# Recombination of the two matmul products moved from a ScalarE seed in PSUM to two VectorE steps, with the TensorE unit order and warm-up rearranged

A Trainium2 kernel in raw Bass, reviewed for correctness before it was run.

## The reference

~~~python
import numpy as np
import jax
import jax.numpy as jnp
def _softmax(x, axis=-1):
    return jax.nn.softmax(x, axis=axis)
def _gelu(x):
    return jax.nn.gelu(x, approximate=True)
def _silu(x):
    return jax.nn.silu(x)
def _sigmoid(x):
    return jax.nn.sigmoid(x)
def _layernorm(x, axis=-1, eps=1e-05):
    m = jnp.mean(x, axis=axis, keepdims=True)
    v = jnp.var(x, axis=axis, keepdims=True)
    return (x - m) / jnp.sqrt(v + eps)
def _scatter_add(tgt, idx, src, axis=0):
    return tgt.at[idx].add(src)
def _segment_sum(src, seg, n):
    return jax.ops.segment_sum(src, seg, n)
kernel_name = 'mk_cond_resid_d1_seqx_r2_a8e0ed'
def setup_inputs(seed: int=0):
    np.random.seed(seed)
    _w = jnp.asarray
    def _rec_inputs():
        import jax
        import jax.numpy as jnp
        _rk = jax.random.key(seed)
        x = -0.0001546 + 1 * jax.random.normal(jax.random.fold_in(_rk, 1), (8, 512, 512), jnp.float32)
        _lenS = 512 - jax.random.randint(jax.random.fold_in(_rk, 7), (8,), 0, max(1, 512 // 4) + 1, jnp.int32)
        _lenS2 = 512 - jax.random.randint(jax.random.fold_in(_rk, 8), (8,), 0, max(1, 512 // 4) + 1, jnp.int32)
        itok_B_1_98 = jax.random.randint(jax.random.fold_in(_rk, 11), (8,), 1, 99, jnp.int32)
        return (x, itok_B_1_98)
    x, itok_B_1_98 = _rec_inputs()
    def _L0_cond_setup():
        import jax, jax.numpy as jnp
        import numpy as np
        B = 128
        D = 512
        K = 100
        key = jax.random.key(seed)
        kx, kt, ks = jax.random.split(key, 3)
        x = jax.random.normal(kx, (B, D, D), dtype=jnp.float32)
        T = jax.random.normal(kt, (K, D, D), dtype=jnp.float32)
        fwd_steps = jax.random.randint(ks, (B,), 1, K + 1, dtype=jnp.int64)
        return {'x': x, 'fwd_steps': fwd_steps, 'T': T}
    _L0_cond_all = _L0_cond_setup()
    _L0_cond_in = {k: v for k, v in _L0_cond_all.items() if k in ('T',)}
    del _L0_cond_all
    return {'x': x, 'itok_B_1_98': itok_B_1_98, 'L0_cond_T': _L0_cond_in['T']}
def reference(x, itok_B_1_98, L0_cond_T):
    import jax
    import jax.numpy as jnp
    def _L0_cond_ref(x, fwd_steps, T):
        import jax, jax.numpy as jnp
        import numpy as np
        B = 128
        D = 512
        K = 100
        Tb = T[fwd_steps - 1]
        return jnp.einsum('bij,bjk->bik', Tb, x)
    x = x + _L0_cond_ref(x, itok_B_1_98, L0_cond_T)
    return x
_drawn_inputs = setup_inputs
def setup_inputs(seed=0):
    import zlib
    import numpy as np
    out = dict(_drawn_inputs(seed))
    spreads = {}
    factors = {}
    for name, (base, spread) in spreads.items():
        noise = np.random.default_rng([zlib.crc32(name.encode()), seed]).standard_normal(out[name].shape)
        drawn = base * np.exp(spread * noise) if base else spread * noise
        out[name] = jnp.asarray(drawn.astype(out[name].dtype))
    for name, factor in factors.items():
        out[name] = (out[name] * factor).astype(out[name].dtype)
    return out
~~~

## The kernel before

This version passed the check below.

~~~python
import concourse.bass as bass
from concourse import mybir
from contextlib import ExitStack
def cond_resid(nc, x, itok, T, out):
    fp32 = mybir.dt.float32
    fp32r = mybir.dt.float32r
    ALU = mybir.AluOpType
    COPY = mybir.ActivationFunctionType.Copy
    B, D, _ = x.shape
    K = T.shape[0]
    P = 128
    N = D // P
    Q = 32
    G = P // Q
    UNITS = B * N
    PAIRS = UNITS // 2
    X_SLOTS, T_SLOTS, X_SETS, T_SETS, OUT_SLOTS = 4, 2, 3, 4, 2
    RADIX = 4096.0
    LEAN = 1.0 - 0.5 / RADIX
    WARM = 6
    x_part = x.rearrange("b (g u c) k -> b g c u k", g=G, c=Q)
    out_part = out.rearrange("b (g u c) k -> b g c u k", g=G, c=Q)
    T_part = T.rearrange("t (m n q) (g c) -> t g q m n c", n=N, q=Q, g=G)
    itok_row = itok.rearrange("(a b) -> a b", a=1)
    ctx = ExitStack()
    with ctx:
        sb = lambda name, shape, dt: ctx.enter_context(nc.sbuf_tensor(name, shape, dt))
        ps = lambda name, shape: ctx.enter_context(nc.psum_tensor(name, shape, fp32))
        sem = lambda name: ctx.enter_context(nc.semaphore(name))
        x_sb = [sb(f"x_sb{s}", [P, N, D], fp32) for s in range(X_SLOTS)]
        first_T = sb("first_T", [P, G, P], fp32)
        T_sb = [sb(f"T_sb{s}", [P, G, N, P], fp32) for s in range(T_SLOTS)]
        xH = [sb(f"xH{s}", [P, N, D], fp32r) for s in range(X_SETS)]
        xL = [sb(f"xL{s}", [P, N, D], fp32r) for s in range(X_SETS)]
        xD = [sb(f"xD{s}", [P, N, D], fp32r) for s in range(X_SETS)]
        TH_r = [sb(f"TH_r{s}", [P, 2, N, P], fp32r) for s in range(T_SETS)]
        TL = [sb(f"TL{s}", [P, 2, N, P], fp32r) for s in range(T_SETS)]
        TD_r = [sb(f"TD_r{s}", [P, 2, N, P], fp32r) for s in range(T_SETS)]
        out_sb = [sb(f"out_sb{s}", [P, N, D], fp32) for s in range(OUT_SLOTS)]
        eye = sb("eye", [P, P], fp32)
        turned = ps("turned", [P, 2, N, P])
        xH_copy = ps("xH_copy", [P, 2, D])
        same = [ps(f"same{i}", [P, D]) for i in range(2)]
        diff = [ps(f"diff{i}", [P, D]) for i in range(2)]
        eye_step = sem("eye_step")
        x_loaded = [sem(f"x_loaded{s}") for s in range(X_SLOTS)]
        first_T_loaded = sem("first_T_loaded")
        T_loaded = [sem(f"T_loaded{s}") for s in range(T_SLOTS)]
        turned_ready = sem("turned_ready")
        TH_ready = sem("TH_ready")
        TL_ready = sem("TL_ready")
        TD_ready = sem("TD_ready")
        xH_ready = sem("xH_ready")
        xH_copied = sem("xH_copied")
        first_xL_ready = [sem(f"first_xL_ready{n}") for n in range(N)]
        xL_ready = sem("xL_ready")
        xD_ready = sem("xD_ready")
        same_ready = sem("same_ready")
        seeded = sem("seeded")
        diff_ready = sem("diff_ready")
        sum_ready = sem("sum_ready")
        stored = [sem(f"stored{s}") for s in range(OUT_SLOTS)]
        last_stored = sem("last_stored")
        block = ctx.enter_context(nc.Block())
        def T_pairs(k):
            return [p for p in ([1, 2] if k == 0 else [k + 2]) if p < PAIRS]
        def x_halves(k):
            return [h for h in ([2, 3] if k == 0 else [k + 3]) if h < 2 * B]
        def half(tiles, h):
            return tiles[h // 2 % X_SETS][:, 2 * (h % 2):2 * (h % 2) + 2]
        def load_x(eng, b, g):
            s = b % X_SLOTS
            eng.dma_start(x_sb[s][g * Q:(g + 1) * Q], x_part[b, g]).then_inc(x_loaded[s], 16)
        def store(eng, b, g, tiles, done):
            eng.dma_start(out_part[b, g, :, tiles], out_sb[b % OUT_SLOTS][g * Q:(g + 1) * Q, tiles]).then_inc(done, 16)
        @block.sync
        def _(sp):
            def matrix(b):
                t = sp.value_load(itok_row[0:1, bass.ds(b, 1)]) - 1
                t = t + (t < 0) * K
                t = t * (t > 0)
                t = t + (t > K - 1) * (K - 1 - t)
                return sp.snap(t, min_val=0, max_val=K - 1)
            def load_T(t, b, g):
                sp.dma_start(T_sb[b % T_SLOTS][g * Q:(g + 1) * Q],
                             T_part[bass.ds(t, 1), g].rearrange("a q m n c -> (a q) m n c")
                             ).then_inc(T_loaded[b % T_SLOTS], 16)
            t = matrix(0)
            for g in range(G):
                sp.dma_start(first_T[g * Q:(g + 1) * Q],
                             T_part[bass.ds(t, 1), g, :, :, 0].rearrange("a q m c -> (a q) m c")
                             ).then_inc(first_T_loaded, 16)
            for g in range(G):
                load_T(t, 0, g)
            for g in range(G):
                load_x(sp, 1, g)
            t = matrix(1)
            for g in range(G):
                load_T(t, 1, g)
            for b in range(2, X_SLOTS):
                for g in range(G):
                    load_x(sp, b, g)
            for b in range(B):
                if b + T_SLOTS < B:
                    t = matrix(b + T_SLOTS)
                    sp.wait_ge(turned_ready, (b + 1) * N)
                    for g in range(G):
                        load_T(t, b + T_SLOTS, g)
                if b < B - 1:
                    sp.wait_ge(sum_ready, (b + 1) * N)
                    for g in range(G):
                        store(sp, b, g, slice(0, N), stored[b % OUT_SLOTS])
                    if b + X_SLOTS < B:
                        for g in range(G):
                            load_x(sp, b + X_SLOTS, g)
            sp.wait_ge(sum_ready, UNITS - 1)
            for g in range(G):
                store(sp, B - 1, g, slice(0, N - 1), last_stored)
            sp.wait_ge(sum_ready, UNITS)
            for g in range(G // 2):
                store(sp, B - 1, g, slice(N - 1, N), last_stored)
            sp.wait_ge(last_stored, 16 * 2 * G)
            for s in range(OUT_SLOTS):
                sp.wait_ge(stored[s], 16 * G * ((B - 2 - s) // OUT_SLOTS + 1))
        @block.scalar
        def _(act):
            def cut_x(b, u):
                act.wait_ge(x_loaded[b % X_SLOTS], 16 * G)
                nc.scalar.activation(xH[0][:, u], x_sb[0][:, u], COPY, scale=LEAN).then_inc(xH_ready, 1)
            def cut_x_half(h):
                b = h // 2
                act.wait_ge(x_loaded[b % X_SLOTS], 16 * G * (b // X_SLOTS + 1))
                if b >= X_SETS:
                    act.wait_ge(same_ready, (b - X_SETS + 1) * N)
                i = 2 * (h % 2)
                nc.scalar.activation(half(xH, h), x_sb[b % X_SLOTS][:, i:i + 2], COPY, scale=LEAN).then_inc(xH_ready, 2)
            def copy_xH_half(h):
                act.wait_ge(xH_ready, 2 * h + 2)
                if h > 2:
                    act.wait_ge(xD_ready, 2 * h)
                nc.scalar.activation(xH_copy[:], half(xH, h).bitcast(fp32), COPY).then_inc(xH_copied, 2)
            def cut_T(U):
                act.wait_ge(turned_ready, U + 1)
                nc.scalar.activation(TH_r[U // 2][:, U % 2], turned[:, U % 2], COPY, scale=LEAN / RADIX).then_inc(TH_ready, 1)
            def cut_T_pair(p):
                act.wait_ge(turned_ready, 2 * p + 2)
                if p >= T_SETS:
                    act.wait_ge(same_ready, 2 * (p - T_SETS) + 2)
                    act.wait_ge(TD_ready, 2 * (p - T_SETS) + 2)
                nc.scalar.activation(TH_r[p % T_SETS][:], turned[:], COPY, scale=LEAN / RADIX).then_inc(TH_ready, 2)
            def seed(U):
                act.wait_ge(same_ready, U + 1)
                if U >= 2:
                    act.wait_ge(sum_ready, U - 1)
                nc.scalar.activation(diff[U % 2][:], same[U % 2][:], COPY, scale=-(RADIX + 1.0)).then_inc(seeded, 1)
            for g in range(G):
                load_x(act, 0, g)
            cut_x(0, 0)
            cut_x(0, 1)
            cut_T(0)
            cut_x(0, 2)
            cut_x(0, 3)
            cut_T(1)
            for k in range(PAIRS):
                seed(2 * k)
                for p in T_pairs(k)[:1]:
                    cut_T_pair(p)
                for h in x_halves(k)[:1]:
                    cut_x_half(h)
                seed(2 * k + 1)
                for h in x_halves(k)[:1]:
                    copy_xH_half(h)
                for p in T_pairs(k)[1:]:
                    cut_T_pair(p)
                for h in x_halves(k)[1:]:
                    cut_x_half(h)
                    copy_xH_half(h)
            act.wait_ge(sum_ready, UNITS)
            for g in range(G // 2, G):
                store(act, B - 1, g, slice(N - 1, N), last_stored)
        @block.gpsimd
        def _(pool):
            nc.gpsimd.memset(eye[:], 0.0).then_inc(eye_step, 1)
            pool.wait_ge(eye_step, 1)
            nc.gpsimd.affine_select(out=eye[:], in_=eye[:], compare_op=ALU.not_equal, fill=1.0,
                                    base=0, pattern=[[-1, P]], channel_multiplier=1).then_inc(eye_step, 1)
            def first_xL(u):
                pool.wait_ge(xH_ready, u + 1)
                nc.gpsimd.tensor_tensor(xL[0][:, u], x_sb[0][:, u], xH[0][:, u].bitcast(fp32), ALU.subtract
                                        ).then_inc(first_xL_ready[u], 1)
            def cut_x_half(h):
                b, i = h // 2, 2 * (h % 2)
                pool.wait_ge(xH_ready, 2 * h + 2)
                nc.gpsimd.tensor_tensor(half(xL, h), x_sb[b % X_SLOTS][:, i:i + 2], half(xH, h).bitcast(fp32),
                                        ALU.subtract).then_inc(xL_ready, 2)
            def cut_T(U):
                pool.wait_ge(TL_ready, U + 1)
                nc.gpsimd.tensor_tensor(TD_r[U // 2][:, U % 2], TH_r[U // 2][:, U % 2].bitcast(fp32),
                                        TL[U // 2][:, U % 2].bitcast(fp32), ALU.subtract).then_inc(TD_ready, 1)
            def cut_T_pair(p):
                s = p % T_SETS
                pool.wait_ge(TL_ready, 2 * p + 2)
                if p >= T_SETS:
                    pool.wait_ge(diff_ready, 2 * (p - T_SETS) + 2)
                nc.gpsimd.tensor_tensor(TD_r[s][:], TH_r[s][:].bitcast(fp32), TL[s][:].bitcast(fp32), ALU.subtract
                                        ).then_inc(TD_ready, 2)
            for u in (0, 2, 3):
                first_xL(u)
            cut_T(0)
            cut_T(1)
            for k in range(PAIRS):
                for h in x_halves(k)[:1]:
                    cut_x_half(h)
                for p in T_pairs(k)[:1]:
                    cut_T_pair(p)
                for h in x_halves(k)[1:]:
                    cut_x_half(h)
                for p in T_pairs(k)[1:]:
                    cut_T_pair(p)
        @block.vector
        def _(dve):
            def first_xL(u):
                dve.wait_ge(xH_ready, u + 1)
                nc.vector.tensor_tensor(xL[0][:, u], x_sb[0][:, u], xH[0][:, u].bitcast(fp32), ALU.subtract
                                        ).then_inc(first_xL_ready[u], 1)
            def first_xD(u):
                dve.wait_ge(first_xL_ready[u], 1)
                nc.vector.scalar_tensor_tensor(xD[0][:, u], xL[0][:, u].bitcast(fp32), -RADIX,
                                               xH[0][:, u].bitcast(fp32), ALU.mult, ALU.add).then_inc(xD_ready, 1)
            def cut_x_half(h):
                dve.wait_ge(xL_ready, 2 * h - N + 2)
                dve.wait_ge(xH_copied, 2 * h - N + 2)
                if h // 2 >= X_SETS:
                    dve.wait_ge(diff_ready, (h // 2 - X_SETS + 1) * N)
                nc.vector.scalar_tensor_tensor(half(xD, h), half(xL, h).bitcast(fp32), -RADIX, xH_copy[:],
                                               ALU.mult, ALU.add).then_inc(xD_ready, 2)
            def turn(U):
                b, n = U // N, U % N
                if U == 0:
                    dve.wait_ge(first_T_loaded, 16 * G)
                    rows = first_T[:]
                else:
                    dve.wait_ge(T_loaded[b % T_SLOTS], 16 * G * (b // T_SLOTS + 1))
                    rows = T_sb[b % T_SLOTS][:, :, n]
                if U >= 2:
                    dve.wait_ge(TL_ready, U - 1)
                nc.vector.transpose(turned[:, U % 2].rearrange("p u (m q) -> p m u q", q=Q),
                                    rows.rearrange("p m (u c) -> p m u c", c=Q)).then_inc(turned_ready, 1)
            def cut_T(U):
                dve.wait_ge(TH_ready, U + 1)
                nc.vector.scalar_tensor_tensor(TL[U // 2][:, U % 2], TH_r[U // 2][:, U % 2].bitcast(fp32), -RADIX,
                                               turned[:, U % 2], ALU.mult, ALU.add).then_inc(TL_ready, 1)
            def cut_T_pair(p):
                s = p % T_SETS
                dve.wait_ge(TH_ready, 2 * p + 2)
                nc.vector.scalar_tensor_tensor(TL[s][:], TH_r[s][:].bitcast(fp32), -RADIX, turned[:],
                                               ALU.mult, ALU.add).then_inc(TL_ready, 2)
            def sum_up(U):
                b, n = U // N, U % N
                dve.wait_ge(diff_ready, U + 1)
                if n == 0 and b >= OUT_SLOTS:
                    dve.wait_ge(stored[b % OUT_SLOTS], 16 * G * (b // OUT_SLOTS))
                nc.vector.tensor_tensor(out_sb[b % OUT_SLOTS][:, n], x_sb[b % X_SLOTS][:, n], diff[U % 2][:],
                                        ALU.subtract).then_inc(sum_ready, 1)
            turn(0)
            first_xL(1)
            cut_T(0)
            first_xD(1)
            first_xD(0)
            turn(1)
            cut_T(1)
            first_xD(2)
            first_xD(3)
            for k in range(PAIRS):
                for p in T_pairs(k)[:1]:
                    turn(2 * p)
                    turn(2 * p + 1)
                if k:
                    sum_up(2 * k - 1)
                for p in T_pairs(k)[:1]:
                    cut_T_pair(p)
                sum_up(2 * k)
                for h in x_halves(k)[:1]:
                    cut_x_half(h)
                for p in T_pairs(k)[1:]:
                    turn(2 * p)
                    turn(2 * p + 1)
                    cut_T_pair(p)
                for h in x_halves(k)[1:]:
                    cut_x_half(h)
            sum_up(UNITS - 1)
        @block.tensor
        def _(pe):
            def warm_up():
                for i in range(2):
                    for j in range(N):
                        nc.tensor.matmul(diff[i][:, j * P:(j + 1) * P], eye[:], eye[:], start=(j == 0), stop=(j == N - 1))
                for _ in range(WARM):
                    nc.tensor.matmul(same[1][:, 0:P], eye[:], eye[:], start=True, stop=True)
            def multiply_same(U):
                b, n = U // N, U % N
                p, i, s = U // 2 % T_SETS, U % 2, b % X_SETS
                if U >= 2:
                    pe.wait_ge(seeded, U - 1)
                pe.wait_ge(TH_ready, U + 1)
                for j in range(N):
                    if n == 0:
                        pe.wait_ge(xH_ready, b * N + j + 1)
                    nc.tensor.matmul(same[U % 2][:], TH_r[p][:, i, j], xH[s][:, j], start=(j == 0), stop=False)
                pe.wait_ge(TL_ready, U + 1)
                for j in range(N):
                    if n == 0 and b == 0:
                        pe.wait_ge(first_xL_ready[j], 1)
                    elif n == 0:
                        pe.wait_ge(xL_ready, (b - 1) * N + j + 1)
                    done = nc.tensor.matmul(same[U % 2][:], TL[p][:, i, j], xL[s][:, j], start=False, stop=(j == N - 1))
                done.then_inc(same_ready, 1)
            def multiply_diff(U):
                b, n = U // N, U % N
                p, i, s = U // 2 % T_SETS, U % 2, b % X_SETS
                pe.wait_ge(seeded, U + 1)
                pe.wait_ge(TD_ready, U + 1)
                for j in range(N):
                    if n == 0:
                        pe.wait_ge(xD_ready, b * N + j + 1)
                    done = nc.tensor.matmul(diff[U % 2][:], TD_r[p][:, i, j], xD[s][:, j], start=False,
                                            stop=(j == N - 1), skip_group_check=True)
                done.then_inc(diff_ready, 1)
            pe.wait_ge(eye_step, 2)
            warm_up()
            for U in range(UNITS):
                multiply_same(U)
                if U:
                    multiply_diff(U - 1)
            multiply_diff(UNITS - 1)
def kernel(x, itok_B_1_98, L0_cond_T):
    import numpy as np
    import concourse.bacc as bacc
    from concourse.bass_utils import run_bass_kernel_spmd
    nc = bacc.Bacc("TRN2", target_bir_lowering=False, num_devices=1)
    arrays, args = {}, []
    for name, a in (("x", x), ("itok", itok_B_1_98), ("T", L0_cond_T)):
        arrays[name] = np.ascontiguousarray(a)
        args.append(nc.dram_tensor(name, arrays[name].shape, mybir.dt.from_np(arrays[name].dtype),
                                   kind="ExternalInput").ap())
    out = nc.dram_tensor("out", arrays["x"].shape, mybir.dt.float32, kind="ExternalOutput").ap()
    cond_resid(nc, *args, out)
    return run_bass_kernel_spmd(nc, [arrays], core_ids=[0]).results[0]["out"]
~~~

## The change

The kernel adds `T[itok-1] @ x` to `x` in split precision: each 128-row unit takes one group of products into `same` and one into `diff`, and the result is `x + (RADIX+1)*same - diff`. The change stops copying a scaled `same` into the `diff` bank as an accumulation seed. VectorE now forms `rest = x - diff` and then `(RADIX+1)*same + rest`. This frees ScalarE of one pass per unit, makes `diff` an ordinary accumulation group, and lets TensorE run both groups of a unit back to back.

~~~diff
--- before.py
+++ after.py
@@ -16,9 +16,9 @@
     PAIRS = UNITS // 2
     X_SLOTS, T_SLOTS, X_SETS, T_SETS, OUT_SLOTS = 4, 2, 3, 4, 2
     RADIX = 4096.0
     LEAN = 1.0 - 0.5 / RADIX
-    WARM = 6
+    WARM = 14
     x_part = x.rearrange("b (g u c) k -> b g c u k", g=G, c=Q)
     out_part = out.rearrange("b (g u c) k -> b g c u k", g=G, c=Q)
     T_part = T.rearrange("t (m n q) (g c) -> t g q m n c", n=N, q=Q, g=G)
     itok_row = itok.rearrange("(a b) -> a b", a=1)
@@ -35,8 +35,9 @@
         xD = [sb(f"xD{s}", [P, N, D], fp32r) for s in range(X_SETS)]
         TH_r = [sb(f"TH_r{s}", [P, 2, N, P], fp32r) for s in range(T_SETS)]
         TL = [sb(f"TL{s}", [P, 2, N, P], fp32r) for s in range(T_SETS)]
         TD_r = [sb(f"TD_r{s}", [P, 2, N, P], fp32r) for s in range(T_SETS)]
+        rest = [sb(f"rest{i}", [P, D], fp32) for i in range(2)]
         out_sb = [sb(f"out_sb{s}", [P, N, D], fp32) for s in range(OUT_SLOTS)]
         eye = sb("eye", [P, P], fp32)
         turned = ps("turned", [P, 2, N, P])
         xH_copy = ps("xH_copy", [P, 2, D])
@@ -55,9 +56,9 @@
         first_xL_ready = [sem(f"first_xL_ready{n}") for n in range(N)]
         xL_ready = sem("xL_ready")
         xD_ready = sem("xD_ready")
         same_ready = sem("same_ready")
-        seeded = sem("seeded")
+        rest_ready = sem("rest_ready")
         diff_ready = sem("diff_ready")
         sum_ready = sem("sum_ready")
         stored = [sem(f"stored{s}") for s in range(OUT_SLOTS)]
         last_stored = sem("last_stored")
@@ -147,13 +148,8 @@
                 if p >= T_SETS:
                     act.wait_ge(same_ready, 2 * (p - T_SETS) + 2)
                     act.wait_ge(TD_ready, 2 * (p - T_SETS) + 2)
                 nc.scalar.activation(TH_r[p % T_SETS][:], turned[:], COPY, scale=LEAN / RADIX).then_inc(TH_ready, 2)
-            def seed(U):
-                act.wait_ge(same_ready, U + 1)
-                if U >= 2:
-                    act.wait_ge(sum_ready, U - 1)
-                nc.scalar.activation(diff[U % 2][:], same[U % 2][:], COPY, scale=-(RADIX + 1.0)).then_inc(seeded, 1)
             for g in range(G):
                 load_x(act, 0, g)
             cut_x(0, 0)
             cut_x(0, 1)
@@ -161,14 +157,12 @@
             cut_x(0, 2)
             cut_x(0, 3)
             cut_T(1)
             for k in range(PAIRS):
-                seed(2 * k)
                 for p in T_pairs(k)[:1]:
                     cut_T_pair(p)
                 for h in x_halves(k)[:1]:
                     cut_x_half(h)
-                seed(2 * k + 1)
                 for h in x_halves(k)[:1]:
                     copy_xH_half(h)
                 for p in T_pairs(k)[1:]:
                     cut_T_pair(p)
@@ -257,12 +251,15 @@
                                                ALU.mult, ALU.add).then_inc(TL_ready, 2)
             def sum_up(U):
                 b, n = U // N, U % N
                 dve.wait_ge(diff_ready, U + 1)
+                nc.vector.tensor_tensor(rest[U % 2][:], x_sb[b % X_SLOTS][:, n], diff[U % 2][:], ALU.subtract
+                                        ).then_inc(rest_ready, 1)
                 if n == 0 and b >= OUT_SLOTS:
                     dve.wait_ge(stored[b % OUT_SLOTS], 16 * G * (b // OUT_SLOTS))
-                nc.vector.tensor_tensor(out_sb[b % OUT_SLOTS][:, n], x_sb[b % X_SLOTS][:, n], diff[U % 2][:],
-                                        ALU.subtract).then_inc(sum_ready, 1)
+                dve.wait_ge(rest_ready, U + 1)
+                nc.vector.scalar_tensor_tensor(out_sb[b % OUT_SLOTS][:, n], same[U % 2][:], RADIX + 1.0, rest[U % 2][:],
+                                               ALU.mult, ALU.add).then_inc(sum_ready, 1)
             turn(0)
             first_xL(1)
             cut_T(0)
             first_xD(1)
@@ -291,18 +288,15 @@
             sum_up(UNITS - 1)
         @block.tensor
         def _(pe):
             def warm_up():
-                for i in range(2):
-                    for j in range(N):
-                        nc.tensor.matmul(diff[i][:, j * P:(j + 1) * P], eye[:], eye[:], start=(j == 0), stop=(j == N - 1))
                 for _ in range(WARM):
                     nc.tensor.matmul(same[1][:, 0:P], eye[:], eye[:], start=True, stop=True)
             def multiply_same(U):
                 b, n = U // N, U % N
                 p, i, s = U // 2 % T_SETS, U % 2, b % X_SETS
                 if U >= 2:
-                    pe.wait_ge(seeded, U - 1)
+                    pe.wait_ge(sum_ready, U - 1)
                 pe.wait_ge(TH_ready, U + 1)
                 for j in range(N):
                     if n == 0:
                         pe.wait_ge(xH_ready, b * N + j + 1)
@@ -317,23 +311,20 @@
                 done.then_inc(same_ready, 1)
             def multiply_diff(U):
                 b, n = U // N, U % N
                 p, i, s = U // 2 % T_SETS, U % 2, b % X_SETS
-                pe.wait_ge(seeded, U + 1)
                 pe.wait_ge(TD_ready, U + 1)
                 for j in range(N):
                     if n == 0:
                         pe.wait_ge(xD_ready, b * N + j + 1)
-                    done = nc.tensor.matmul(diff[U % 2][:], TD_r[p][:, i, j], xD[s][:, j], start=False,
-                                            stop=(j == N - 1), skip_group_check=True)
+                    done = nc.tensor.matmul(diff[U % 2][:], TD_r[p][:, i, j], xD[s][:, j], start=(j == 0),
+                                            stop=(j == N - 1))
                 done.then_inc(diff_ready, 1)
             pe.wait_ge(eye_step, 2)
             warm_up()
             for U in range(UNITS):
                 multiply_same(U)
-                if U:
-                    multiply_diff(U - 1)
-            multiply_diff(UNITS - 1)
+                multiply_diff(U)
 def kernel(x, itok_B_1_98, L0_cond_T):
     import numpy as np
     import concourse.bacc as bacc
     from concourse.bass_utils import run_bass_kernel_spmd
~~~

## The check

The check is the build for the chip, then a run in the instruction-level simulator with its race detector on. The run must end, and the outputs must be finite and agree with the reference within bounds. The ways it can end:

A. it passes
B. a data race: two accesses to the same memory (SBUF, PSUM or DRAM) that nothing orders, a PSUM bank conflict among them
C. a semaphore race: a wait that different increments can meet, or an increment or clear that is not ordered with a wait and can change what the wait sees
D. deadlock or hang: instructions wait on each other for ever, whether the build finds the cycle, the simulator stops, or the run times out
E. NaN or inf turns up in an output or on the way
F. wrong values: finite, but they differ from the reference by more than the check allows
G. a read of memory that was never written or still holds another tile's data, or an access out of bounds
H. the build refuses the kernel: no space, an operand or instruction that the hardware rules do not allow, or a check of the builder such as low-precision accumulation
I. the chip stops the program with an error

## The review, before the run

**Algebra.** `TD·xD` expands to `TH·xH - R·TH·xL - TL·xH + R·TL·xL`. So `(R+1)*same - diff` is `(R·TH+TL)(xH+xL)`, which is the wanted product. The signs in `sum_up` match, and magnitudes stay harmless.

**PSUM `same` and `diff`.**
- The eight banks are full: `turned` 2, `xH_copy` 2, `same` 2, `diff` 2. Each `same` or `diff` tensor is exactly one bank.
- `diff` now opens with `start=(j == 0)` over the full `[P, D]`, so dropping its warm-up writes is safe.
- Reuse: `multiply_same(U)` waits `sum_ready >= U-1`, the completion of `sum_up(U-2)`. This frees both banks of that parity, and `multiply_diff(U)` follows on the same engine.
- `sum_up(U)` reads `same` behind `diff_ready >= U+1`. TensorE completes in order, so the `same` group is finished by then.
- Each new VectorE instruction has only one PSUM input.

**`rest`.** The read after write is covered by `dve.wait_ge(rest_ready, U + 1)`. The overwrite two units later is ordered through `diff_ready` back to `sum_ready >= U-1`. SBUF grows by 4 KiB to about 190.5 KiB per partition, which fits.

**Lost ScalarE gating.** Without `seed`, ScalarE runs further ahead. Its remaining waits on `same_ready`, `TD_ready`, `xD_ready` and `turned_ready` still protect `xH`, `TH_r` and `xH_copy`. Nothing refers to `seeded` any more.

**Deadlock.** In trip k, `sum_up(2k)` needs `TD_ready >= 2k+1`, and both T pair k and x half k+1 were prepared by trip k-2 or earlier. `same(2k)` needs `sum_up(2k-2)`, issued in trip k-1. No cycle was found. Totals agree: 32 increments each on `same_ready`, `diff_ready`, `rest_ready` and `sum_ready`.

**`xD` for batch 0: the place that deserves the least trust.** VectorE's prologue is `turn(0)`, `first_xL(1)`, `cut_T(0)`, `first_xD(1)`, `first_xD(0)`, `turn(1)`, `cut_T(1)`, `first_xD(2)`, `first_xD(3)`. Column 1 of `xD[0]` is therefore written before column 0, and both increment the one counter `xD_ready`.

The reader is `pe.wait_ge(xD_ready, b * N + j + 1)` in `multiply_diff`. For U = 0, j = 0 it waits for 1, which `first_xD(1)` supplies. The matmul then reads `xD[0][:, 0]`, which only the second increment covers. At j = 1 the threshold 2 covers both columns, and j = 2 and 3 match their order. Only the first matmul is exposed.

Before the change the loop ran `multiply_same(1)` ahead of `multiply_diff(0)`. That call waits `TL_ready >= 2`, supplied by `cut_T(1)`, which VectorE issues after both `first_xD(1)` and `first_xD(0)`. This hidden edge made the count safe. The new loop runs `multiply_diff(U)` directly after `multiply_same(U)`.

For U = 0, TensorE has now seen only `eye_step >= 2`, `TH_ready >= 1` and these:
- `TL_ready >= 1`, which precedes every `first_xD`;
- the `xH_ready` and `first_xL_ready` waits, whose producers all run before or independently of `first_xD(0)`;
- `TD_ready >= 1`, from GpSimd, which itself waited only on `xH_ready`, `TL_ready` 1 and its own earlier work.

None of these follows `first_xD(0)`. The write of `xD[0][:, 0]` and its matmul read are unordered.

Timing may hide it. If x arrives last, GpSimd's three `first_xL` calls delay `TD_ready` well past `first_xD(0)`. If T arrives last, GpSimd's `first_xL(2)`, `first_xL(3)` and `cut_T(0)` (about 1.1 µs each) run against two VectorE passes of roughly 0.6 µs each, so `TD_ready` again comes well past `first_xD(0)`. A detector that follows the increment meeting the threshold reports the race either way. An actually early read would meet unwritten SBUF.

**Other counts.** `xL_ready` and `xH_ready` are incremented in column order. Later `xD` halves are also in order.

Chances: A 0.20, B 0.66, C 0.04, D 0.02, E 0.02, F 0.01, G 0.04, H 0.01, I 0.00.

Forecast: B.

## The result

The version failed with a data race.

~~~text
RaceCondition: Single-core race (core 0)
READ(xD0) without proper synchronization with prior op WRITE(xD0) which is DVE instruction #5, but this READ is only synchronized with DVE instructions through #4.
Prior Instruction I-770 : DVE TensorScalarPtr wait:S[first_xL_ready0]>=1 out=[dt.float32r@xD0_set:[[2048, 128], [1, 512]]] in=[dt.float32@xL0_set:[[2048, 128], [1, 512]], -4096, dt.float32@xH0_set:[[2048, 128], [1, 512]]] op0=AluOpType.mult reverse0=False op1=AluOpType.add reverse1=False apply_transpose=False is_tensor_scalar_addr=False is_scalar_tensor_tensor=True is_tensor_tensor_scan=False negate_second_output=False  update:S[xD_ready]++1
Current Instruction I-1122 :  PE Matmult wait:S[xD_ready]>=1 out=[dt.float32@diff0_set:[[512, 128], [1, 512]]] in=[dt.float32r@xD0_set:[[2048, 128], [1, 512]], dt.float32r@TD_r0_set:[[1024, 128], [1, 128]]] start_tensor_calc=True stop_tensor_calc=False tile_size=(128, 128) tile_position=(0, 0) 
~~~

## The repair

A later version passed the same check. Against the failing version:

~~~diff
--- before.py
+++ after.py
@@ -315,7 +315,7 @@
                 pe.wait_ge(TD_ready, U + 1)
                 for j in range(N):
                     if n == 0:
-                        pe.wait_ge(xD_ready, b * N + j + 1)
+                        pe.wait_ge(xD_ready, max(2, b * N + j + 1))
                     done = nc.tensor.matmul(diff[U % 2][:], TD_r[p][:, i, j], xD[s][:, j], start=(j == 0),
                                             stop=(j == N - 1))
                 done.then_inc(diff_ready, 1)
~~~

## Why

The fault is a count that does not say which column was written. VectorE's prologue issues `turn(0)`, `first_xL(1)`, `cut_T(0)`, `first_xD(1)`, `first_xD(0)`, and then `turn(1)`. Column 1 of `xD[0]` is therefore written before column 0, and both writes end in `.then_inc(xD_ready, 1)`. The reader assumes ascending order: `pe.wait_ge(xD_ready, b * N + j + 1)`.

The message fits this instruction by instruction. Counting VectorE instructions from one, `first_xD(1)` is #4 and `first_xD(0)` is #5. The prior write waits `S[first_xL_ready0]>=1`, which among the VectorE instructions only `first_xD(0)` does. The current matmul waits `S[xD_ready]>=1`, a threshold that occurs only for b = 0, n = 0, j = 0. It opens `diff0` with `start_tensor_calc=True`, so it is the first matmul of `multiply_diff(0)`. The first increment comes from #4, hence "only synchronized with DVE instructions through #4", while the matmul reads `xD[0][:, 0]`, which #5 writes.

No other wait on TensorE's path supplies the edge. `multiply_same(0)` takes `TL_ready >= 1`, which is #3. Of its `first_xL_ready` waits, only column 1 is a VectorE product, #2. Its `TH_ready` and `xH_ready` waits lead back at most to `turn(0)`, #1. `TD_ready >= 1` comes from GpSimd's `cut_T(0)`, which rests on `TL_ready` 1.

The out-of-order prologue and the per-column count were already in the passing version. Other waits hid the mismatch there, by two routes:
- `multiply_diff(0)` waited `seeded >= 1`. On ScalarE, `seed(0)` stands after `cut_T(1)`, which waits `turned_ready >= 2`. That is `turn(1)`, VectorE #6, behind `first_xD(0)`.
- `multiply_same(1)` ran before `multiply_diff(0)`. It waits `TH_ready >= 2`, which leads back to the same `turn(1)`, and `TL_ready >= 2`, which is `cut_T(1)`, VectorE #7.

The change deleted the `seeded` wait and also put `multiply_diff(U)` directly after `multiply_same(U)`. Either route alone would have ordered the read by this reading of the code, so both steps were needed to expose it. Keeping either one was not run.

The repair is one line: `pe.wait_ge(xD_ready, max(2, b * N + j + 1))`. For b = 0, j = 0 it raises the threshold from 1 to 2. Every other threshold was already at least 2 and is unchanged. The first two increments can only come from #4 and #5, since `first_xD(2)` follows them in the same queue. A count of 2 therefore means that both columns are written. Columns 2 and 3 are produced in order, so thresholds 3 and 4 were right.

This adds the missing order between write and read; it does not merely quiet the detector. Issuing `first_xD(0)` before `first_xD(1)` should also make the count match the column, but this was not run.

The rest of the change has no part in the fault: `rest`, `rest_ready`, the second step of `sum_up`, `start=(j == 0)` on `diff`, and `WARM = 14`. All of it stands untouched in the version that passed.

The evidence does not settle whether on a chip the matmul would run before the write. The message reports missing order, not a wrong value.

## On a chip

Harm is possible, since the code leaves the first `diff` matmul free to read `xD[0][:, 0]` before VectorE has written it, and the first 128-row unit of batch 0 could then be wrong. The Trainium skill, "Trainium Architecture — The Big Picture", says that engines synchronize only through semaphores and that unsynchronized access to shared memory is a real hazard. How often the read would win depends on when x and T arrive, and no chip run is shown.

## The review in hindsight

The review named the cause and the right letter. The step that decided it was writing out the prologue order and setting it beside the threshold: column 1 "is therefore written before column 0, and both increment the one counter". It then listed TensorE's earlier waits and found that "None of these follows `first_xD(0)`", which is what the tool reported as "through #4".

One part was incomplete. "This hidden edge made the count safe" credits only the `TL_ready >= 2` wait in `multiply_same(1)`. The deleted `pe.wait_ge(seeded, U + 1)` carried the same order, through `seed(0)` after ScalarE's `cut_T(1)` and its `turned_ready >= 2`. The `TH_ready >= 2` wait in `multiply_same(1)` did so as well. The paragraph headed "Lost ScalarE gating" checked the buffers ScalarE protects, but not what the `seeded` wait had ordered for TensorE.

A smaller slip is in the deadlock paragraph: T pair 1 is prepared in trip 0, one trip before its use, not two. The conclusion is unaffected.

## What to carry to other kernels

When several writes increment one semaphore and a reader waits on a per-column count, list the increments in the producer's program order and check that count j + 1 really covers column j. When a wait is deleted or units are reordered, follow what each lost wait implied through the other engines' program order. A counter that is wrong by itself can be safe only because of such an edge, and it is no longer safe once the last one is gone.
